# A change to a kernel

A Trainium2 kernel in raw Bass. Each change is traced through the code before it is run; then its result is given, and at the end why.

## The inputs

From the reference program:

~~~python
kernel_name = 'mk_xattn_ffn_d2_seqx_r8_3fcbf3'
~~~

The reference program's inputs, by name, type and shape:

~~~text
x: float32 [8, 128, 512]
ctx_4096: float32 [8, 128, 512]
mask_BxSxS2_bk0: bool [8, 128, 128]
L0_xattn_position_bias: float32 [32, 128, 128]
L0_xattn_ln_weight: float32 [512]
L0_xattn_w_q: float32 [4096, 512]
L0_xattn_w_k: float32 [4096, 512]
L0_xattn_w_v: float32 [4096, 512]
L0_xattn_w_out: float32 [512, 4096]
L0_ffn_weight: float32 [512, 512]
L1_xattn_Wq: float32 [512, 512]
L1_xattn_Wk: float32 [512, 128]
L1_xattn_Wv: float32 [512, 128]
L1_xattn_Wo: float32 [512, 512]
L1_ffn_lora_A: float32 [8, 16, 512]
L1_ffn_lora_B: float32 [8, 512, 16]
L1_ffn_W: float32 [512, 512]
L1_ffn_bias: float32 [512]
L1_ffn_lora_weights: float32 [8]
~~~

## The kernel

This version passes the check below. Parts that the changes do not touch are left out, as marked.

~~~python
from contextlib import ExitStack
import concourse.bass as bass
from concourse import mybir
F32 = mybir.dt.float32
F32R = mybir.dt.float32r
BF16 = mybir.dt.bfloat16
F16 = mybir.dt.float16
U8 = mybir.dt.uint8
U32 = mybir.dt.uint32
ALU = mybir.AluOpType
ACT = mybir.ActivationFunctionType
AX_X = mybir.AxisListType.X
P = 128
B = 8
TOK = B * P
D = 512
DC = D // P
H0 = 32
GH = 2
G = H0 // GH
PAIRS = B // 2
U = 2 * GH
UC = U * P
STEPS = G * PAIRS
PER_LOOP = 2 * PAIRS
LOOPS = STEPS // PER_LOOP
HALF = TOK // 2
WCOLS = DC * GH * P
# ... lines 29 to 31 left out
ROUND = 1.5 * 2.0 ** 23
# ... lines 33 to 35 left out
LORA_SCALE = 2.0
TINY = 1e-30
def wait(eng, sem, count):
    if isinstance(count, int) and count <= 0:
        return
    eng.wait_ge(sem, count)
def build_program(nc, x, ctxT, w0, pos_bias, mask, lnw, ffn_w, wq1, wkv1, wo1, lora_a,
                  lora_b, lora_w, w1T, bias1, out):
    with ExitStack() as whole:
        def sem(name):
            return whole.enter_context(nc.semaphore(name))
        def psum(name):
            return whole.enter_context(nc.psum_tensor(name, [P, UC], F32))
        def sb(name, shape, dt, stack=whole):
            return stack.enter_context(nc.sbuf_tensor(name, shape, dt))
        banks = [psum(f"bank{i}") for i in range(8)]
        pQ, pK, pV, pS, pT, pA = banks[:6]
        pY = banks[6:]
        ident = sb("ident", [P, P], F32)
        identb = sb("identb", [P, P], BF16)
        y = sb("y", [P, B, D], F32)
        cT = [sb(f"cT_{n}", [P, DC, TOK], F32R) for n in ("hi", "lo")]
        craw = sb("craw", [P, 2, DC, HALF], F32)
        wscale = sb("wscale", [P, DC], F32)
# ... lines 60 to 65 stand in the diff
        l0 = ExitStack()
        def s0(name, shape, dt):
            return sb(name, shape, dt, l0)
        wv = [wv0, [s0(f"wv1_{n}", [P, DC, GH * P], F32R) for n in ("hi", "lo")]]
# ... lines 70 to 73 left out
        raw = {m: s0(f"raw_{m}", [P, WCOLS], F32) for m in "qkvo"}
        qT = s0("qT", [P, GH, TOK], F32)
        kT = s0("kT", [P, GH, TOK], F32)
        V = s0("V", [P, B, GH * P], F32)
# ... lines 78 to 81 left out
        S = s0("S", [P, 2, GH, P], F32)
# ... lines 83 to 115 left out
        q_done, k_done, v_done = sem("q_done"), sem("k_done"), sem("v_done")
        q_out, k_out, v_out = sem("q_out"), sem("k_out"), sem("v_out")
        comb_done, sc_done, biased, maxed = sem("comb_done"), sem("sc_done"), sem("biased"), sem("maxed")
        exp_done, recip_done, rsum_done, normed = sem("exp_done"), sem("recip_done"), sem("rsum_done"), sem("normed")
        t_done, pt_out, pv_done = sem("t_done"), sem("pt_out"), sem("pv_done")
# ... lines 121 to 144 stand in the diff
        x2T = [sb(f"x2T_{n}", [P, DC, 2 * P], F32R) for n in ("hi", "lo")]
        w1s = [sb(f"l1_w_{n}", [P, DC, D], F32R) for n in ("hi", "lo")]
        q1T = [[sb(f"q1T{i}_{n}", [P, DC, 2 * P], F32R) for n in ("hi", "lo")] for i in range(2)]
        v1 = sb("v1", [P, B, P], F32)
        hC = sb("hC", [P, D], F32)
        x3T = [sb(f"x3T_{n}", [P, DC, P], F32R) for n in ("hi", "lo")]
# ... lines 151 to 153 left out
        oT = [sb(f"oT_{n}", [P, DC, P], F32R) for n in ("hi", "lo")]
# ... lines 155 to 157 left out
        kbd = [c[:, :, :].rearrange("p a n -> p (a n)").rearrange("p (s g k) -> p s g k", s=4, g=KVH) for c in cT]
        small_raw = craw[:, 0].rearrange("p c n -> p (c n)")
        wkv_raw, la, lb = small_raw[:, 0:2 * D], small_raw[:, 2 * D:3 * D], small_raw[:, 3 * D:4 * D]
# ... lines 161 to 168 stand in the diff
        kd_in = sem("kd_in0"), sem("kd_in1")
        lora_done, w1_merged, wq_chain = sem("lora_done"), sem("w1_merged"), sem("wq_chain")
        wkv_hi, wkv_split, wq1_hi, wq1_split = sem("wkv_hi"), sem("wkv_split"), sem("wq1_hi"), sem("wq1_split")
        wo1_hi, wo1_split, w1_hi, w1_split = sem("wo1_hi"), sem("wo1_split"), sem("w1_hi"), sem("w1_split")
        kv_done, k1_hi, k1_split, v1_out = sem("kv_done"), sem("k1_hi"), sem("k1_split"), sem("v1_out")
# ... lines 174 to 195 stand in the diff
                beside[UNITS * (b + 1) + i] += [item]
        for p in range(1, PAIRS):
            for i, item in ((0, ("stats", p, 0)), (1, ("quant", p)), (3, ("ffn_transpose", p)),
                            (4, ("ffn_product", 2 * p)), (4, ("ffn_product", 2 * p + 1)), (7, ("stats", p, 1)),
# ... lines 200 to 212 left out
        misc_at = {}
        all_tasks = early + plan
        stats_order = [item for item in all_tasks if item[0] == "stats"]
# ... lines 216 to 221 stand in the diff
        def stat_cols(item):
            return slice(item[1] % 2, item[1] % 2 + 1) if item[2] == 2 else slice(0, 2)
        def is_last(it):
            return isinstance(it, int) and it == LOOPS - 1
# ... lines 226 to 239 left out
        def _(sp):
# ... lines 241 to 272 left out
            def group(it, par):
# ... lines 274 to 276 left out
                if not (is_last(it) and par == 1):
# ... lines 278 to 281 left out
                    sp.dma_start(pb[1 - par][:, :, :],
                                 pos_bias[bass.ds(g + 1, 1)].rearrange("a p h k -> p (a h) k"))\
                        .then_inc(pb_in[1 - par], 16)
# ... lines 285 to 289 left out
            for par in range(2):
                group(LOOPS - 1, par)
            for w, names, landed in ((wq1, "qk", wq1_in), (wo1, "vo", wo1_in)):
# ... lines 293 to 299 stand in the diff
            sp.dma_start(biasb[:, :], bias1.partition_broadcast(P)).then_inc(bias_in, 16)
            sp.wait_ge(k1_split, 2)
            sp.wait_ge(zeroed, 1)
            for p in range(PAIRS):
                if p >= 2:
                    sp.wait_ge(s1_done, UNITS * 2 * (p - 1))
# ... lines 306 to 318 left out
        def _(pool):
# ... lines 320 to 342 left out
            def step(it, u):
# ... lines 344 to 347 left out
                pool.tensor_tensor(comb[:, :, :, :],
                                   pb[par][:, :, :].unsqueeze(1).to_broadcast([P, 2, GH, P]),
                                   mb[:, 2 * s:2 * s + 2, :].unsqueeze(2).to_broadcast([P, 2, GH, P]),
                                   ALU.add).then_inc(comb_done, 1)
            steps(pool, step)
            pool.wait_ge(q_done, STEPS)
            pool.memset(ones[:, :], 1.0).then_inc(pchain, 1)
            pool.wait_ge(wmax_done, 1)
            for c in range(DC):
                pool.tensor_tensor(wsdiag[:, c * P:(c + 1) * P], ident[:, :], wscale[:, c:c + 1].to_broadcast([P, P]),
                                   ALU.mult).then_inc(diag_done, 1)
# ... lines 359 to 365 stand in the diff
                    pool.wait_ge(pchain, 3)
                    pool.sem_inc(zeroed, 1)
                if kind == "stats":
                    n += 1
                    cols = stat_cols(item)
                    pool.wait_ge(ve1_done, n)
                    pool.tensor_tensor(rs1[item[2]][:, cols], ve1[item[2]][:, cols], mhalf[:, cols], ALU.pow)\
                        .then_inc(rs1_done, 1)
# ... lines 374 to 383 left out
        def _(act):
            def copy(dst, src, done):
                act.activation(dst, src, ACT.Copy).then_inc(done, 1)
# ... lines 387 to 427 left out
            def task(item):
                kind = item[0]
                n = item[1] if len(item) > 1 else 0
                if kind in MISC:
                    k = misc_at[item]
                    m = M[k % 2]
                if kind in ("transpose", "o_transpose"):
                    dst = oT if kind == "o_transpose" else x3T
                    w = slice(0, P)
                    if kind == "transpose" and item[2] == 2:
                        dst, w = x2T, slice((n % 2) * P, (n % 2 + 1) * P)
                    act.wait_ge(m_done, k + 1)
                    copy(dst[0][:, :, w], m[:, :].rearrange("p (c n) -> p c n", c=DC), m_hi)
                elif kind == "q_product":
                    act.wait_ge(m_done, k + 1)
# ... lines 443 to 451 stand in the diff
                    wait(act, t1_done, n - 1)
                    if n % UNITS == 0:
                        wait(act, o1_done, n // UNITS - 1)
                    for i in range(U):
                        j = n % UNITS * U + i
                        act.activation(Pr1[:, n % 2, i, :], SC[n % 2][:, i * P:(i + 1) * P], ACT.Exp,
                                       bias=nm1[:, n % 2, i:i + 1], accum_out=sum1[:, n // UNITS % 2, j:j + 1])\
                            .then_inc(exp1_done, 1)
                elif kind == "probs_t" and not copied_by_dve(n):
                    act.wait_ge(t1_done, n + 1)
                    wait(act, pv1_done, n - 1)
                    copy(PT1[:, n % 2, :], PTB[n % 2][:, :], pt1_out[n % 2])
            def step(it, u):
# ... lines 465 to 469 left out
                h, half = qk_task(u)
# ... lines 471 to 510 stand in the diff
        def _(pe):
            TERMS = [(0, 0), (0, 1), (1, 0)]
            def project(bank, w, acts, h, half, done):
                n = 0
                for a, b in TERMS:
                    for c in range(DC):
                        mm = pe.matmul(bank[:, :], w[a][:, h, c, :], acts[b][:, c, half * HALF:(half + 1) * HALF],
# ... lines 518 to 523 stand in the diff
                    (a, w), c = TERMS[k // DC], k % DC
                    b = 2 * s + i
                    mm = pe.matmul(pV[:, i * GH * P:(i + 1) * GH * P], cT[a][:, c, b * P:(b + 1) * P],
# ... lines 527 to 558 left out
            def task(item):
                kind = item[0]
                n = item[1] if len(item) > 1 else 0
                if kind in MISC:
# ... lines 563 to 571 stand in the diff
                        for c in range(DC):
                            j = i * DC + c
# ... lines 574 to 591 stand in the diff
                    for c in range(DC):
                        mm = pe.transpose(m[:, c * P:(c + 1) * P], src[:, c * P:(c + 1) * P], ident[:, :])
                    mm.then_inc(m_done, 1)
# ... lines 595 to 601 stand in the diff
                        for a, b in TERMS:
                            for c in range(DC):
                                mm = pe.matmul(m[:, i * 2 * P:(i + 1) * 2 * P], wq1s[a][:, c, oc * P:(oc + 1) * P],
                                               x2T[b][:, c, :], start=(j == 0), stop=(j == 3 * DC - 1))
                                j += 1
                    mm.then_inc(m_done, 1)
# ... lines 608 to 617 stand in the diff
                        mm = pe.matmul(SC[n % 2][:, :], q[a][:, c, (b % 2) * P:(b % 2 + 1) * P],
                                       kbd[k][:, slot, 4 * hf:4 * hf + 4, :], start=(j == 0), stop=(j == 2))
# ... lines 620 to 627 stand in the diff
                    mm.then_inc(t1_done, 1)
# ... lines 629 to 636 stand in the diff
                        g = 4 * hf + i
                        col = c * P + g * HD1
                        mm = pe.matmul(OB[b % 2][:, col:col + HD1], PT1[:, n % 2, i * P:(i + 1) * P],
                                       v1[:, b, g * HD1:(g + 1) * HD1], start=True, stop=True)
                    mm.then_inc(pv1_done, 1)
                elif kind == "o_transpose":
# ... lines 643 to 645 left out
                    mm.then_inc(m_done, 1)
                elif kind in ("wo_product", "w1_product"):
                    if kind == "wo_product":
                        src, w1, before = oT, wo1s, ("o_transpose", n)
                        pe.wait_ge(wo1_split, 2)
# ... lines 651 to 657 stand in the diff
                            mm = pe.matmul(m[:, :], src[a][:, c, :], w1[w][:, c, :], start=(j == 0), stop=(j == 3 * DC - 1))
                            j += 1
                    mm.then_inc(m_done, 1)
            def step(it, u):
                t, par, s = it * PER_LOOP + u, u // PAIRS, u % PAIRS
                g = it * 2 + par
                last = is_last(it)
                n = min(t + 2, STEPS) if isinstance(t, int) else t + 2
# ... lines 666 to 673 stand in the diff
                    b, h = 2 * s + i // GH, i % GH
                    mm = pe.matmul(pS[:, i * P:(i + 1) * P], qT[:, h, b * P:(b + 1) * P],
                                   kT[:, h, b * P:(b + 1) * P], start=True, stop=True)
                mm.then_inc(sc_done, 1)
                if not (last and u >= PER_LOOP - 2):
                    h, half = qk_task(u)
                    if s >= 2:
                        wait(pe, split["q"], 2 * (g + 1) + h + 1)
# ... lines 682 to 687 stand in the diff
                mm.then_inc(t_done, 1)
                has_v = not (last and par == 1)
                if has_v:
                    if s == 0:
# ... lines 692 to 703 stand in the diff
                for i in range(U):
                    b, h = 2 * s + i // GH, i % GH
                    mm = pe.matmul(pA[:, i * P:(i + 1) * P], V[:, b, h * P:(h + 1) * P],
                                   PT[:, i * P:(i + 1) * P], start=True, stop=True)
# ... lines 708 to 731 stand in the diff
                wait(pe, y_added, 2 * t)
                for i in range(2):
                    n = 0
                    for a, w in TERMS:
                        for h in range(GH):
                            mm = pe.matmul(pY[i][:, :], aT[a][:, i * GH + h, :], wo[par][w][:, h, :],
                                           start=(n == 0), stop=(n == 3 * GH - 1))
# ... lines 739 to 757 stand in the diff
        def _(dve):
            def sub_hi(dst, src, hi, done, n=1):
                dve.tensor_tensor(dst, src, hi.bitcast(F32), ALU.subtract).then_inc(done, n)
# ... lines 761 to 826 left out
            def round_ffn():
# ... lines 828 to 838 left out
                dve.tensor_scalar(big_raw, big_raw, ROUND, None, ALU.subtract).then_inc(wmax_done, 1)
            def add_y(o_count, s, i):
                wait(dve, o_done, o_count)
                b = 2 * s + i
                dve.tensor_tensor(y[:, b, :], pY[i][:, :], y[:, b, :], ALU.add).then_inc(y_added, 1)
            links = [0]
            def link(ins):
                links[0] += 1
# ... lines 847 to 852 stand in the diff
                if kind in MISC:
                    k = misc_at[item]
                    m = M[k % 2]
                if kind == "stats":
                    w = item[2]
                    tiles = (n,) if w == 2 else (2 * n, 2 * n + 1)
                    if w == 0:
                        dve.wait_ge(y_added, 2 * (STEPS - PAIRS + n + 1))
# ... lines 861 to 867 stand in the diff
                    dve.wait_ge(chain, links[0])
                    for b in tiles:
                        dve.bn_aggr(mv1[w][:, b % 2, :], st1[w][:, b % 2, :]).then_inc(chain, 1)
                    links[0] += len(tiles)
                    dve.wait_ge(chain, links[0])
                    cols = stat_cols(item)
                    dve.tensor_scalar(ve1[w][:, cols], mv1[w][:, cols, 1], EPS, None, ALU.add).then_inc(ve1_done, 1)
                elif kind in ("quant", "norm2", "norm3"):
                    w = ("quant", "norm2", "norm3").index(kind)
                    before = {"quant": ("stats", n, 0), "norm2": ("stats", n, 1), "norm3": ("stats", n, 2)}[kind]
                    dve.wait_ge(rs1_done, 1 + stats_order.index(before))
                    for b in ((n,) if w == 2 else (2 * n, 2 * n + 1)):
                        h = (hA[:, b % 2, :], hB[:, b % 2, :], hC[:, :])[w]
                        dve.tensor_scalar(h, y[:, b, :], mv1[w][:, b % 2, 0:1], rs1[w][:, b % 2:b % 2 + 1],
                                          ALU.subtract, ALU.mult).then_inc((chain, hB_done, hC_done)[w], 1)
                    if kind == "quant":
                        links[0] += 2
                        dve.wait_ge(chain, links[0])
# ... lines 886 to 927 stand in the diff
                    w = slice(0, P)
# ... lines 929 to 942 stand in the diff
                    dve.tensor_reduce(nm1[:, n % 2, :], SC[n % 2][:, :].rearrange("p (u k) -> p u k", u=U), AX_X,
                                      ALU.max, negate=True).then_inc(max1_done, 1)
                elif kind == "probs_t" and copied_by_dve(n):
# ... lines 946 to 948 left out
                elif kind == "o_norm":
# ... lines 950 to 952 left out
                    dve.tensor_tensor(o1[:, :].rearrange("p (h d) -> p h d", h=H1),
                                      OB[n % 2][:, :].rearrange("p (h d) -> p h d", h=H1),
# ... lines 955 to 967 stand in the diff
                last = is_last(it)
# ... lines 969 to 971 left out
                dve.tensor_tensor(S[:, :, :, :], pS[:, :].rearrange("p (b h n) -> p b h n", b=2, h=GH),
                                  comb[:, :, :, :], ALU.add).then_inc(biased, 1)
# ... lines 974 to 977 left out
                    split_more()
# ... lines 979 to 984 stand in the diff
                dve.tensor_tensor(rsum[:, :].rearrange("p (b h) -> p b h", b=2),
                                  rsum[:, :].rearrange("p (b h) -> p b h", b=2),
                                  seen[:, 2 * s:2 * s + 2].unsqueeze(2).to_broadcast([P, 2, GH]),
                                  ALU.mult).then_inc(rsum_done, 1)
                wait(dve, rsum_done, t + 1)
                dve.tensor_tensor(Pr[:, :, :], Pr[:, :, :], rsum[:, :].unsqueeze(2).to_broadcast([P, U, P]),
                                  ALU.mult).then_inc(normed, 1)
                if last and par == 1 and s == 0:
# ... lines 993 to 1001 stand in the diff
                    wait(dve, w_hi, hi_count)
                    sub_hi(flat3(dst[1]), raw[m][:, :], flat3(dst[0]), split[m])
                if s == 0 and not last:
                    wait(dve, v_done, t + 4)
                    split_whole("v", wv[par], g + 3, 6 * g + 1)
                if s in (1, 2) and not (last and par == 1):
                    h = s - 1
                    wait(dve, q_done, t + 2)
# ... lines 1010 to 1019 left out
                if s == 3 and not (last and par == 1):
                    wait(dve, o_done, t - 3)
                    split_whole("o", wo[1 - par], g + 2, (6 * g if not last else 6 * g - 1) + 6)
                wait(dve, ahi_done, t + 1)
# ... lines 1024 to 1043 stand in the diff
                task(item)
def flat3(w):
# ... lines 1046 to 1087 left out
~~~

## The check

Each version is built for the chip and then run in the instruction-level simulator with its race detector on. The run must end, and the outputs must be finite and agree with the reference within bounds. A version can fail by a data race, a semaphore race, a deadlock, NaN or inf, wrong values, a read of memory that it has not written, or a refusal by the build. The simulator fills memory that was never written with NaN and refuses most reads of bytes that still belong to an earlier tile. The race detector takes semaphore waits and drains, with what follows from them, as order. Queue order serves between TensorE's matmuls and transposes, except in the row-tile case below; on another engine it does not order a compute instruction's write after an earlier compute instruction's read, whatever the distance. It also counts as data races, when nothing orders them, two engines on one PSUM bank and 32-partition quadrant, reads included; two matmuls from different row tiles of one tiling mode into one bank and quadrant; and two Pool instructions in which different Q7 cores both read or both write the same 16 partitions, the cores being counted from each operand's start partition. A wait on an engine's compute instruction covers its earlier compute instructions. Most reads of SBUF or PSUM bytes last written under another tensor's name are refused, padding included.

## Change 1, to the kernel above

~~~diff
--- before.py
+++ after.py
@@ -60,6 +60,13 @@
         winv = sb("winv", [P, DC], F32)
         mhalf = sb("mhalf", [P, B], F32)
         loraw = sb("loraw", [P, 1], F32)
+        st1 = [sb(f"st1_{i}", [P, 2, 6], F32) for i in range(3)]
+        mv1 = [sb(f"mv1_{i}", [P, 2, 2], F32) for i in range(3)]
+        ve1 = [sb(f"ve1_{i}", [P, 2], F32) for i in range(3)]
+        rs1 = [sb(f"rs1_{i}", [P, 2], F32) for i in range(3)]
+        amax = sb("amax", [P, 2], F32)
+        ascale = sb("ascale", [P, 2], F32)
+        ainv = sb("ainv", [P, 2], F32)
         wv0 = [sb(f"wv0_{n}", [P, DC, GH * P], F32R) for n in ("hi", "lo")]
         def bank_of(b):
             return banks[3 + b % 3]
@@ -121,24 +128,17 @@
         ahi_done, a_split, o_done, y_added = sem("ahi_done"), sem("a_split"), sem("o_done"), sem("y_added")
         stored = sem("stored")
         l0.close()
-        ffnT = sb("ffnT", [P, DC, D], BF16)
-        v1T = sb("v1T", [P, TOK], F32)
+        k1T = [sb(f"k1T_{n}", [P, TOK], F32R) for n in ("hi", "lo")]
         ones = sb("ones", [P, P], F32)
         wsdiag = sb("wsdiag", [P, DC * P], F32)
-        st1 = [sb(f"st1_{i}", [P, 2, 6], F32) for i in range(3)]
-        mv1 = [sb(f"mv1_{i}", [P, 2, 2], F32) for i in range(3)]
-        ve1 = [sb(f"ve1_{i}", [P, 2], F32) for i in range(3)]
-        rs1 = [sb(f"rs1_{i}", [P, 2], F32) for i in range(3)]
-        amax = sb("amax", [P, 2], F32)
-        ascale = sb("ascale", [P, 2], F32)
-        ainv = sb("ainv", [P, 2], F32)
         wq1s = [sb(f"l1_wq_{n}", [P, DC, D], F32R) for n in ("hi", "lo")]
         hA = sb("hA", [P, 2, D], F32)
         hB = sb("hB", [P, 2, D], F32)
         xq = sb("xq", [P, 2, D], BF16)
         xqT = sb("xqT", [P, 2, DC, P], BF16)
         o16 = sb("o16", [P, 2, D], F16)
-        k1T = [sb(f"k1T_{n}", [P, TOK], F32R) for n in ("hi", "lo")]
+        ffnT = sb("ffnT", [P, DC, D], BF16)
+        v1T = sb("v1T", [P, TOK], F32)
         wsb = sb("wsb", [P, D], F32)
         biasb = sb("biasb", [P, D], F32)
         wo1s = [sb(f"l1_wo_{n}", [P, DC, D], F32R) for n in ("hi", "lo")]
@@ -161,8 +161,6 @@
         big_raw = craw[:, 1]
         wkv1s = wv[0]
         M, PTB, OB, SC = banks[0:2], banks[2:4], banks[4:6], banks[6:8]
-        LORA_BANKS = [banks[i] for i in (3, 5, 6, 7)]
-        VT_BANKS = [banks[i] for i in (2, 4)]
         ffn_in, small_in, loraw_in, bias_in = sem("ffn_in"), sem("small_in"), sem("loraw_in"), sem("bias_in")
         wq1_in, wo1_in, w1_in = sem("wq1_in"), sem("wo1_in"), sem("w1_in")
         wmax_done, chain, pchain = sem("wmax_done"), sem("chain"), sem("pchain")
@@ -174,22 +172,27 @@
         vt_done, vt_out, zeroed, lb_scaled = sem("vt_done"), sem("vt_out"), sem("zeroed"), sem("lb_scaled")
         wT_done, wT_out, wsb_done, wsb_out, diag_done = (sem("wT_done"), sem("wT_out"), sem("wsb_done"),
                                                           sem("wsb_out"), sem("diag_done"))
-        ve1_done, rs1_done, m_done, m_out, m_hi = sem("ve1_done"), sem("rs1_done"), sem("m_done"), sem("m_out"), sem("m_hi")
+        ve1_done, rs1_done, m_done, m_hi = sem("ve1_done"), sem("rs1_done"), sem("m_done"), sem("m_hi")
+        m_out = sem("m_out0"), sem("m_out1")
         xq_done, o16_done, x2_done, hB_done, hC_done = (sem("xq_done"), sem("o16_done"), sem("x2_done"), sem("hB_done"),
                                                         sem("hC_done"))
         s1_done, max1_done, exp1_done = sem("s1_done"), sem("max1_done"), sem("exp1_done")
         t1_done, pv1_done, o1_done = sem("t1_done"), sem("pv1_done"), sem("o1_done")
         pt1_out = sem("pt1_out0"), sem("pt1_out1")
         bias_added, x4_done = sem("bias_added"), sem("x4_done")
-        MISC = ("ffn_transpose", "ffn_product", "transpose", "q_product", "o_transpose", "wo_product", "w1_product")
+        MISC = ("ffn_w", "v_transpose", "lora", "ffn_transpose", "ffn_product", "transpose", "q_product", "o_transpose", "wo_product", "w1_product")
         UNITS = 2 * DC
         ALL_UNITS = UNITS * B
-        early = [("stats", 0, 0), ("quant", 0), ("ffn_transpose", 0)]
-        plan = [("ffn_product", 0), ("ffn_product", 1), ("wo_split",), ("lora",), ("stats", 0, 1), ("norm2", 0), ("transpose", 0, 2), ("transpose", 1, 2),
+        early = [("stats", 0, 0), ("quant", 0), ("ffn_w", 0), ("ffn_w", 1), ("ffn_w", 2), ("ffn_w", 3),
+                 ("ffn_transpose", 0), ("ffn_product", 0), ("ffn_product", 1), ("v_transpose", 0), ("v_transpose", 1)]
+        plan = [("wq_split", 0), ("wq_split", 1), ("stats", 0, 1), ("norm2", 0), ("transpose", 0, 2), ("transpose", 1, 2),
                 ("q_product", 0, 0), ("q_product", 0, 1), ("scores", 0), ("scores", 1), ("exps", 0)]
         beside = {n: [] for n in range(ALL_UNITS + UNITS)}
         for c in range(DC):
-            beside[c + 1] += [("w1_split", c)]
+            beside[c + 2] += [("lora", c)]
+            beside[c + 3] += [("w1_split", c)]
+        for i in range(2):
+            beside[i + 1] += [("wo_split", i)]
         for b in range(B):
             for i, item in enumerate([("o_norm", b), ("o_transpose", b), ("wo_product", b), ("stats", b, 2),
                                       ("norm3", b), ("transpose", b, 3), ("w1_product", b)]):
@@ -216,6 +219,9 @@
         for item in all_tasks:
             if item[0] in MISC:
                 misc_at[item] = len(misc_at)
+        def left(item):
+            k = misc_at[item]
+            return m_out[k % 2], k // 2 + 1
         def copied_by_dve(n):
             return n % 4 == 3
         block = whole.enter_context(nc.Block())
@@ -293,7 +299,7 @@
                 for i, m in enumerate(names):
                     sp.wait_ge(split[m], 2 * G if w is wq1 else G)
                     sp.dma_start(raw[m][:, :].rearrange("p (c n) -> p c n", c=2), w[:, 2 * i:2 * i + 2]).then_inc(landed, 16)
-            sp.wait_ge(wT_done, DC)
+            sp.wait_ge(*left(("ffn_w", DC - 1)))
             sp.dma_start(big_raw, w1T).then_inc(w1_in, 16)
             sp.wait_ge(q_done, STEPS)
             sp.wait_ge(k_done, STEPS)
@@ -359,7 +365,7 @@
             n = 0
             for item in all_tasks:
                 kind = item[0]
-                if item == plan[0]:
+                if item == ("ffn_product", 0):
                     pool.wait_ge(kv_done, 4)
                     for c in cT:
                         pool.memset(c[:, :, :].bitcast(F32), 0.0).then_inc(pchain, 1)
@@ -443,9 +449,22 @@
                     c = 2 * item[2]
                     act.activation(q1T[n % 2][0][:, c:c + 2, :], m[:, :].rearrange("p (c n) -> p c n", c=2), ACT.Copy,
                                    scale=SCALE1).then_inc(m_hi, 1)
+                elif kind == "ffn_w":
+                    act.wait_ge(m_done, k + 1)
+                    copy(ffnT[:, n, :], m[:, :], m_out[k % 2])
+                elif kind == "v_transpose":
+                    act.wait_ge(m_done, k + 1)
+                    copy(v1[:, 4 * n:4 * n + 4, :], m[:, :].rearrange("p (b n) -> p b n", b=4), m_out[k % 2])
+                elif kind == "wq_split":
+                    act.wait_ge(wq1_in, 32)
+                    act.wait_ge(q_done, STEPS)
+                    copy(wq1s[0][:, 2 * n:2 * n + 2, :], raw["qk"[n]][:, :].rearrange("p (c n) -> p c n", c=2), wq1_hi)
+                elif kind == "wo_split":
+                    act.wait_ge(wo1_in, 32)
+                    act.wait_ge(o_done, STEPS)
+                    copy(wo1s[0][:, 2 * n:2 * n + 2, :], raw["vo"[n]][:, :].rearrange("p (c n) -> p c n", c=2), wo1_hi)
                 elif kind == "w1_split":
-                    if n == 0:
-                        act.wait_ge(w1_merged, DC)
+                    act.wait_ge(w1_merged, n + 1)
                     copy(w1s[0][:, n, :], big_raw[:, n, :], w1_hi)
                 elif kind == "exps":
                     act.wait_ge(max1_done, n + 1)
@@ -471,40 +490,36 @@
                 if not (is_last(it) and u >= PER_LOOP - 2):
                     evac_qk(q_done, t + 3, pQ, qT, h, half, q_out)
                     evac_qk(k_done, t + 3, pK, kT, h, half, k_out)
+                elif s == 2:
+                    for i in range(2):
+                        act.wait_ge(kv_done, i + 3)
+                        copy(v1T[:, i * HALF:(i + 1) * HALF], banks[i][:, :], v1_out)
+                else:
+                    task(("ffn_w", 2))
+                    task(("ffn_w", 3))
                 if is_last(it) and u == PAIRS:
                     act.wait_ge(small_in, 48)
                     act.wait_ge(v_done, STEPS)
                     copy(flat3(wkv1s[0]), wkv_raw, wkv_hi)
                 wait(act, t_done, t + 1)
                 copy(PT[:, :], pT[:, :], pt_out)
-                if is_last(it) and u >= PAIRS:
-                    act.wait_ge(wT_done, s + 1)
-                    copy(ffnT[:, s, :], pS[:, :], wT_out)
                 wait(act, o_done, t)
                 wait(act, pv_done, t + 1)
                 copy(aT[0][:, :, :], pA[:, :].rearrange("p (u n) -> p u n", u=U), ahi_done)
                 if not (is_last(it) and u >= PAIRS):
                     evac_v(t + 5, s)
+                elif s < 2:
+                    act.wait_ge(kv_done, s + 1)
+                    copy(k1T[0][:, s * HALF:(s + 1) * HALF], pV[:, :], k1_hi)
+                elif s == 2:
+                    task(("ffn_w", 0))
+                    task(("ffn_w", 1))
+                    act.wait_ge(wsb_done, 1)
+                    copy(wsb[:, :], pV[:, :], wsb_out)
                 else:
-                    act.wait_ge(kv_done, s + 1)
-                    half = slice(s % 2 * HALF, (s % 2 + 1) * HALF)
-                    if s < 2:
-                        copy(v1T[:, half], pV[:, :], v1_out)
-                    else:
-                        copy(k1T[0][:, half], pV[:, :], k1_hi)
-                    if s == 2:
-                        act.wait_ge(wq1_in, 32)
-                        act.wait_ge(q_done, STEPS)
-                        for i, m in enumerate("qk"):
-                            copy(wq1s[0][:, 2 * i:2 * i + 2, :], raw[m][:, :].rearrange("p (c n) -> p c n", c=2), wq1_hi)
+                    task(("v_transpose", 0))
+                    task(("v_transpose", 1))
             steps(act, step)
-            act.wait_ge(wo1_in, 32)
-            act.wait_ge(o_done, STEPS)
-            for i, m in enumerate("vo"):
-                copy(wo1s[0][:, 2 * i:2 * i + 2, :], raw[m][:, :].rearrange("p (c n) -> p c n", c=2), wo1_hi)
-            act.wait_ge(vt_done, 2)
-            for half in range(2):
-                copy(v1[:, 4 * half:4 * half + 4, :], VT_BANKS[half][:, :].rearrange("p (b n) -> p b n", b=4), vt_out)
             for item in plan:
                 task(item)
         @block.tensor
@@ -518,6 +533,14 @@
                                        start=(n == 0), stop=(n == 3 * DC - 1))
                         n += 1
                 mm.then_inc(done, 1)
+            def project_kv(bank, cols, half):
+                n = 0
+                for a, b in TERMS:
+                    for c in range(DC):
+                        mm = pe.matmul(bank[:, :], wkv1s[a][:, c, cols], cT[b][:, c, half * HALF:(half + 1) * HALF],
+                                       start=(n == 0), stop=(n == 3 * DC - 1))
+                        n += 1
+                mm.then_inc(kv_done, 1)
             def v_part(par, s, todo):
                 for n in todo:
                     i, k = divmod(n, 3 * DC)
@@ -563,9 +586,8 @@
                     k = misc_at[item]
                     m = M[k % 2]
                     if k < 2:
-                        pe.wait_ge(q_out, STEPS)
-                        pe.wait_ge(k_out, STEPS)
-                    wait(pe, m_out, k - 1)
+                        pe.wait_ge(v1_out, k + 1)
+                    wait(pe, m_out[k % 2], k // 2)
                 if kind == "ffn_transpose":
                     pe.wait_ge(xq_done, n + 1)
                     for i in range(2):
@@ -574,18 +596,24 @@
                             mm = pe.transpose(m[:, :].bitcast(BF16)[:, j * P:(j + 1) * P], xq[:, i, c * P:(c + 1) * P], identb[:, :])
                     mm.then_inc(m_done, 1)
                 elif kind == "ffn_product":
-                    pe.wait_ge(m_out, misc_at[("ffn_transpose", n // 2)] + 1)
+                    if n == 0:
+                        pe.wait_ge(*left(("ffn_w", DC - 1)))
+                    pe.wait_ge(*left(("ffn_transpose", n // 2)))
                     for c in range(DC):
                         mm = pe.matmul(m[:, :], xqT[:, n % 2, c, :], ffnT[:, c, :], start=(c == 0), stop=(c == DC - 1))
                     mm.then_inc(m_done, 1)
+                elif kind == "ffn_w":
+                    pe.wait_ge(wmax_done, 2)
+                    for o in range(DC):
+                        mm = pe.transpose(m[:, o * P:(o + 1) * P], big_raw[:, o, n * P:(n + 1) * P], ident[:, :])
+                    mm.then_inc(m_done, 1)
+                elif kind == "v_transpose":
+                    for i in range(4):
+                        mm = pe.transpose(m[:, i * P:(i + 1) * P], v1T[:, (4 * n + i) * P:(4 * n + i + 1) * P], ident[:, :])
+                    mm.then_inc(m_done, 1)
                 elif kind == "lora":
                     pe.wait_ge(lb_scaled, 1)
-                    pe.wait_ge(wsb_out, 1)
-                    pe.wait_ge(a_split, STEPS)
-                    pe.wait_ge(y_added, 2 * STEPS)
-                    for c in range(DC):
-                        pe.matmul(LORA_BANKS[c][:, :], la[:, c * P:(c + 1) * P], lb, start=True, stop=True)\
-                            .then_inc(lora_done, 1)
+                    pe.matmul(m[:, :], la[:, n * P:(n + 1) * P], lb, start=True, stop=True).then_inc(m_done, 1)
                 elif kind == "transpose":
                     src = hB[:, n % 2, :] if item[2] == 2 else hC[:, :]
                     pe.wait_ge(hB_done if item[2] == 2 else hC_done, n + 1)
@@ -595,7 +623,7 @@
                 elif kind == "q_product":
                     if n == 0:
                         pe.wait_ge(wq1_split, 2)
-                    pe.wait_ge(m_out, misc_at[("transpose", 2 * n + 1, 2)] + 1)
+                    pe.wait_ge(*left(("transpose", 2 * n + 1, 2)))
                     for i in range(2):
                         oc = 2 * item[2] + i
                         j = 0
@@ -608,10 +636,10 @@
                 elif kind == "scores":
                     b, c, hf = n // UNITS, n // 2 % DC, n % 2
                     if n % (2 * UNITS) == 0:
-                        pe.wait_ge(m_out, misc_at[("q_product", b // 2, 1)] + 1)
+                        pe.wait_ge(*left(("q_product", b // 2, 1)))
                         pe.wait_ge(kd_in[b // 2 % 2], 16 * 2 * KVH * (b // 4 + 1))
                     if n < 2:
-                        pe.wait_ge(w1_merged, n + 3)
+                        pe.wait_ge(y_added, 2 * STEPS)
                     wait(pe, exp1_done, U * (n - 1))
                     q, slot = q1T[b // 2 % 2], b % 4
                     for j, (a, k) in enumerate(TERMS):
@@ -620,8 +648,8 @@
                     mm.then_inc(s1_done, 1)
                 elif kind == "probs_t":
                     pe.wait_ge(exp1_done, U * (n + 1))
-                    if n < 2:
-                        pe.wait_ge(vt_out if n == 0 else w1_merged, 1)
+                    if n == 0:
+                        pe.wait_ge(wsb_out, 1)
                     wait(pe, pt1_out[n % 2], n // 2)
                     for i in range(U):
                         mm = pe.transpose(PTB[n % 2][:, i * P:(i + 1) * P], Pr1[:, n % 2, i, :], ident[:, :])
@@ -629,8 +657,7 @@
                 elif kind == "pv":
                     b, c, hf = n // UNITS, n // 2 % DC, n % 2
                     if n % UNITS == 0:
-                        pe.wait_ge(vt_out, 2)
-                        pe.wait_ge(w1_merged, 2)
+                        pe.wait_ge(*left(("v_transpose", 1)))
                         wait(pe, o1_done, b - 1)
                     pe.wait_ge(pt1_out[n % 2], n // 2 + 1)
                     for i in range(U):
@@ -651,7 +678,7 @@
                     else:
                         src, w1, before = x3T, w1s, ("transpose", n, 3)
                         pe.wait_ge(w1_split, DC)
-                    pe.wait_ge(m_out, misc_at[before] + 1)
+                    pe.wait_ge(*left(before))
                     j = 0
                     for a, w in TERMS:
                         for c in range(DC):
@@ -666,8 +693,6 @@
                 wait(pe, q_out, n)
                 wait(pe, k_out, n)
                 wait(pe, biased, t)
-                if last and par == 1:
-                    wait(pe, wT_out, s)
                 if isinstance(it, int) and t == 0:
                     pe.wait_ge(x_split, B)
                 for i in range(U):
@@ -682,6 +707,15 @@
                         wait(pe, split["k"], 2 * (g + 1) + h + 1)
                     project(pQ, wq, xT, h, half, q_done)
                     project(pK, wk, cT, h, half, k_done)
+                elif s == 2:
+                    pe.wait_ge(q_out, STEPS)
+                    pe.wait_ge(k_out, STEPS)
+                    for i in range(2):
+                        project_kv(banks[i], slice(P, 2 * P), i)
+                else:
+                    for c in (2, 3):
+                        task(("ffn_w", c))
+                    task(("ffn_transpose", 0))
                 wait(pe, normed, t + 1)
                 for i in range(U):
                     mm = pe.transpose(pT[:, i * P:(i + 1) * P], Pr[:, i, :], ident[:, :])
@@ -692,12 +726,6 @@
                         wait(pe, split["v"], g + 2)
                     wait(pe, v_out, t + 4)
                     v_part(1 - par, s, range(8))
-                else:
-                    if s == 0:
-                        pe.wait_ge(wmax_done, 2)
-                    for o in range(DC):
-                        mm = pe.transpose(pS[:, o * P:(o + 1) * P], big_raw[:, o, s * P:(s + 1) * P], ident[:, :])
-                    mm.then_inc(wT_done, 1)
                 wait(pe, pt_out, t + 1)
                 wait(pe, v_out, t + 1)
                 wait(pe, a_split, t)
@@ -708,24 +736,26 @@
                 mm.then_inc(pv_done, 1)
                 if has_v:
                     v_part(1 - par, s, range(8, 6 * DC)).then_inc(v_done, 1)
-                else:
+                elif s < 2:
                     if s == 0:
                         pe.wait_ge(wkv_split, 1)
                         pe.wait_ge(v_out, STEPS)
-                    elif s < 3:
-                        pe.wait_ge(v1_out, s)
                     else:
                         pe.wait_ge(k1_split, 1)
-                    w = slice(P, 2 * P) if s < 2 else slice(0, P)
-                    n = 0
-                    for a, b in TERMS:
-                        for c in range(DC):
-                            mm = pe.matmul(pV[:, :], wkv1s[a][:, c, w], cT[b][:, c, s % 2 * HALF:(s % 2 + 1) * HALF],
-                                           start=(n == 0), stop=(n == 3 * DC - 1))
-                            n += 1
-                    mm.then_inc(kv_done, 1)
-                    if s == 3:
-                        task(("ffn_transpose", 0))
+                    project_kv(pV, slice(0, P), s)
+                elif s == 2:
+                    task(("ffn_w", 0))
+                    task(("ffn_w", 1))
+                    pe.wait_ge(k1_split, 2)
+                    pe.wait_ge(pchain, 1)
+                    pe.wait_ge(diag_done, DC)
+                    for c in range(DC):
+                        mm = pe.matmul(pV[:, c * P:(c + 1) * P], ones[:, :], wsdiag[:, c * P:(c + 1) * P],
+                                       start=True, stop=True)
+                    mm.then_inc(wsb_done, 1)
+                else:
+                    for item in early[-4:]:
+                        task(item)
                 if s == 0:
                     wait(pe, split["o"], g + 1)
                 wait(pe, a_split, t + 1)
@@ -739,19 +769,6 @@
                             n += 1
                 mm.then_inc(o_done, 1)
             steps(pe, step)
-            pe.wait_ge(wT_out, DC)
-            pe.wait_ge(pchain, 1)
-            pe.wait_ge(diag_done, DC)
-            for c in range(DC):
-                mm = pe.matmul(pS[:, c * P:(c + 1) * P], ones[:, :], wsdiag[:, c * P:(c + 1) * P], start=True, stop=True)
-            mm.then_inc(wsb_done, 1)
-            pe.wait_ge(v1_out, 2)
-            pe.wait_ge(k1_split, 2)
-            for half in range(2):
-                for i in range(4):
-                    mm = pe.transpose(VT_BANKS[half][:, i * P:(i + 1) * P], v1T[:, (4 * half + i) * P:(4 * half + i + 1) * P],
-                                      ident[:, :])
-                mm.then_inc(vt_done, 1)
             for item in plan:
                 task(item)
         @block.vector
@@ -847,6 +864,13 @@
                 ins.then_inc(chain, 1)
                 dve.wait_ge(chain, links[0])
             his = [0]
+            def quant_end(p):
+                for i in range(2):
+                    dve.tensor_scalar(hA[:, i, :], hA[:, i, :], ainv[:, i:i + 1], ROUND, ALU.mult, ALU.add)\
+                        .then_inc(chain, 1)
+                links[0] += 2
+                dve.wait_ge(chain, links[0])
+                dve.tensor_scalar(xq[:, :, :], hA[:, :, :], ROUND, None, ALU.subtract).then_inc(xq_done, 1)
             def task(item):
                 kind = item[0]
                 n = item[1] if len(item) > 1 else 0
@@ -861,7 +885,7 @@
                     elif w == 1:
                         dve.wait_ge(x2_done, 2 * n + 2)
                     else:
-                        dve.wait_ge(m_out, misc_at[("wo_product", n)] + 1)
+                        dve.wait_ge(*left(("wo_product", n)))
                     for b in tiles:
                         dve.bn_stats(st1[w][:, b % 2, :], y[:, b, :]).then_inc(chain, 1)
                     links[0] += len(tiles)
@@ -886,42 +910,36 @@
                         link(dve.tensor_reduce(amax[:, :], hA[:, :, :], AX_X, ALU.max, apply_absolute_value=True))
                         link(dve.tensor_scalar(ascale[:, :], amax[:, :], 1.0 / QMAX, TINY, ALU.mult, ALU.max))
                         link(dve.reciprocal(ainv[:, :], ascale[:, :]))
-                        for i in range(2):
-                            dve.tensor_scalar(hA[:, i, :], hA[:, i, :], ainv[:, i:i + 1], ROUND, ALU.mult, ALU.add)\
-                                .then_inc(chain, 1)
-                        links[0] += 2
-                        dve.wait_ge(chain, links[0])
-                        dve.tensor_scalar(xq[:, :, :], hA[:, :, :], ROUND, None, ALU.subtract).then_inc(xq_done, 1)
+                        if n > 0:
+                            quant_end(n)
                 elif kind == "ffn_transpose":
                     dve.wait_ge(m_done, k + 1)
-                    dve.tensor_copy(xqT[:, :, :, :].rearrange("p a b n -> p (a b n)"), m[:, :].bitcast(BF16)).then_inc(m_out, 1)
+                    dve.tensor_copy(xqT[:, :, :, :].rearrange("p a b n -> p (a b n)"), m[:, :].bitcast(BF16)).then_inc(m_out[k % 2], 1)
                 elif kind == "ffn_product":
                     if n == 0:
-                        dve.wait_ge(wsb_done, 1)
-                        dve.tensor_copy(wsb[:, :], pS[:, :]).then_inc(wsb_out, 1)
-                        dve.wait_ge(loraw_in, 16)
-                        dve.tensor_scalar(lb, lb, loraw[:, 0:1], LORA_SCALE, ALU.mult, ALU.mult).then_inc(lb_scaled, 1)
                         dve.wait_ge(wsb_out, 1)
                     dve.wait_ge(m_done, k + 1)
                     wait(dve, x2_done, n - 1)
                     dve.scalar_tensor_tensor(o16[:, n % 2, :], wsb[:, :], ascale[:, n % 2:n % 2 + 1], m[:, :],
-                                             ALU.mult, ALU.mult).then_inc(m_out, 1)
-                    dve.wait_ge(m_out, k + 1)
+                                             ALU.mult, ALU.mult).then_inc(m_out[k % 2], 1)
+                    dve.wait_ge(m_out[k % 2], k // 2 + 1)
                     dve.sem_inc(o16_done, 1)
                 elif kind == "lora":
                     dve.wait_ge(w1_in, 16)
-                    for c in range(DC):
-                        dve.wait_ge(lora_done, c + 1)
-                        dve.tensor_tensor(big_raw[:, c, :], LORA_BANKS[c][:, :], big_raw[:, c, :], ALU.add)\
-                            .then_inc(w1_merged, 1)
+                    dve.wait_ge(m_done, k + 1)
+                    dve.tensor_tensor(big_raw[:, n, :], m[:, :], big_raw[:, n, :], ALU.add).then_inc(m_out[k % 2], 1)
+                    dve.wait_ge(m_out[k % 2], k // 2 + 1)
+                    dve.sem_inc(w1_merged, 1)
                 elif kind == "w1_split":
                     dve.wait_ge(w1_hi, n + 1)
+                    dve.wait_ge(wo1_split, 2)
                     sub_hi(w1s[1][:, n, :], big_raw[:, n, :], w1s[0][:, n, :], w1_split)
-                elif kind == "wo_split":
-                    for i, r in enumerate("vo"):
-                        dve.wait_ge(wo1_hi, i + 1)
-                        sub_hi(wo1s[1][:, 2 * i:2 * i + 2, :], raw[r][:, :].rearrange("p (c n) -> p c n", c=2),
-                               wo1s[0][:, 2 * i:2 * i + 2, :], wo1_split)
+                elif kind in ("wq_split", "wo_split"):
+                    w, r, hi, done = ((wq1s, "qk", wq1_hi, wq1_split) if kind == "wq_split" else
+                                      (wo1s, "vo", wo1_hi, wo1_split))
+                    dve.wait_ge(hi, n + 1)
+                    sub_hi(w[1][:, 2 * n:2 * n + 2, :], raw[r[n]][:, :].rearrange("p (c n) -> p c n", c=2),
+                           w[0][:, 2 * n:2 * n + 2, :], done)
                 elif kind in ("transpose", "o_transpose"):
                     his[0] += 1
                     dst = oT if kind == "o_transpose" else x3T
@@ -929,14 +947,14 @@
                     if kind == "transpose" and item[2] == 2:
                         dst, w = x2T, slice((n % 2) * P, (n % 2 + 1) * P)
                     dve.wait_ge(m_hi, his[0])
-                    sub_hi(dst[1][:, :, w], m[:, :].rearrange("p (c n) -> p c n", c=DC), dst[0][:, :, w], m_out)
+                    sub_hi(dst[1][:, :, w], m[:, :].rearrange("p (c n) -> p c n", c=DC), dst[0][:, :, w], m_out[k % 2])
                 elif kind == "q_product":
                     his[0] += 1
                     dve.wait_ge(m_hi, his[0])
                     c = 2 * item[2]
                     q = q1T[n % 2]
                     dve.scalar_tensor_tensor(q[1][:, c:c + 2, :], m[:, :].rearrange("p (c n) -> p c n", c=2), SCALE1,
-                                             q[0][:, c:c + 2, :].bitcast(F32), ALU.mult, ALU.subtract).then_inc(m_out, 1)
+                                             q[0][:, c:c + 2, :].bitcast(F32), ALU.mult, ALU.subtract).then_inc(m_out[k % 2], 1)
                 elif kind == "scores":
                     dve.wait_ge(s1_done, n + 1)
                     wait(dve, exp1_done, U * (n - 1))
@@ -955,13 +973,13 @@
                                       rsum1[:, :].unsqueeze(2).to_broadcast([P, H1, HD1]), ALU.mult).then_inc(o1_done, 1)
                 elif kind == "wo_product":
                     dve.wait_ge(m_done, k + 1)
-                    dve.tensor_tensor(y[:, n, :], m[:, :], y[:, n, :], ALU.add).then_inc(m_out, 1)
+                    dve.tensor_tensor(y[:, n, :], m[:, :], y[:, n, :], ALU.add).then_inc(m_out[k % 2], 1)
                 elif kind == "w1_product":
                     dve.wait_ge(m_done, k + 1)
                     dve.wait_ge(bias_added, n + 1)
                     dve.tensor_tensor(y[:, n, :], m[:, :], y[:, n, :], ALU.add).then_inc(x4_done, 1)
                     dve.wait_ge(x4_done, n + 1)
-                    dve.sem_inc(m_out, 1)
+                    dve.sem_inc(m_out[k % 2], 1)
             def step(it, u):
                 t, par, s = it * PER_LOOP + u, u // PAIRS, u % PAIRS
                 g = it * 2 + par
@@ -979,6 +997,12 @@
                 else:
                     for i in range(2):
                         add_y(t, (s - 1) % PAIRS, i)
+                if last and par == 1 and s == 2:
+                    dve.wait_ge(q_done, STEPS)
+                    dve.wait_ge(k_done, STEPS)
+                    task(("quant", 0))
+                if last and par == 1 and s == 3:
+                    task(("ffn_transpose", 0))
                 wait(dve, exp_done, U * t + U)
                 dve.reciprocal(rsum[:, :], ssum[:, :]).then_inc(recip_done, 1)
                 wait(dve, recip_done, t + 1)
@@ -993,9 +1017,10 @@
                     dve.wait_ge(wkv_hi, 1)
                     sub_hi(flat3(wkv1s[1]), wkv_raw, flat3(wkv1s[0]), wkv_split)
                 if last and par == 1 and s == 2:
-                    dve.wait_ge(q_done, STEPS)
-                    dve.wait_ge(k_done, STEPS)
-                    task(("stats", 0, 0))
+                    quant_end(0)
+                if last and par == 1 and s == 3:
+                    dve.wait_ge(loraw_in, 16)
+                    dve.tensor_scalar(lb, lb, loraw[:, 0:1], LORA_SCALE, ALU.mult, ALU.mult).then_inc(lb_scaled, 1)
                 def split_whole(m, dst, count, hi_count):
                     wait(dve, w_in[m], 16 * count)
                     dve.tensor_copy(flat3(dst[0]), raw[m][:, :]).then_inc(w_hi, 1)
@@ -1024,20 +1049,15 @@
                 sub_hi(aT[1][:, :, :], pA[:, :].rearrange("p (u n) -> p u n", u=U), aT[0][:, :, :], a_split)
                 if isinstance(t, int) and t == 4:
                     round_ffn()
-                if last and par == 1 and s == 2:
-                    for i, m in enumerate("qk"):
-                        dve.wait_ge(wq1_hi, i + 1)
-                        sub_hi(wq1s[1][:, 2 * i:2 * i + 2, :], raw[m][:, :].rearrange("p (c n) -> p c n", c=2),
-                               wq1s[0][:, 2 * i:2 * i + 2, :], wq1_split)
-                if last and par == 1 and s >= 2:
-                    dve.wait_ge(k1_hi, s - 1)
-                    half = slice((s - 2) * HALF, (s - 1) * HALF)
+                if last and par == 1 and s < 2:
+                    dve.wait_ge(k1_hi, s + 1)
+                    half = slice(s * HALF, (s + 1) * HALF)
                     sub_hi(k1T[1][:, half], pV[:, :], k1T[0][:, half], k1_split)
-                    if s == 2:
-                        task(("quant", 0))
-                    else:
-                        task(("ffn_transpose", 0))
+                if last and par == 1 and s == 1:
+                    task(("stats", 0, 0))
             steps(dve, step)
+            task(("ffn_product", 0))
+            task(("ffn_product", 1))
             for i in range(2):
                 add_y(STEPS, PAIRS - 1, i)
             for item in plan:
~~~

### Trace

1. Hunks in order.
- Allocation: `st1`, `mv1`, `ve1`, `rs1`, `amax`, `ascale`, `ainv` leave the layer-1 overlay for permanent space. `k1T` now comes first after `l0.close()`. `ffnT` and `v1T` take its old place.
- `LORA_BANKS` and `VT_BANKS` go. `m_out` becomes two semaphores, and `left(item)` gives semaphore and count.
- `MISC`, `early`, `plan` and `beside` gain ffn_w, v_transpose, lora n, wq_split and wo_split n.
- SP: the w1T load waits on `left(("ffn_w", 3))`. Pool: zeroing of cT is keyed to `("ffn_product", 0)`.
- ACT: new task kinds. K leaves pV at s 0 and 1, V leaves banks 0 and 1 at s 2. The wsb and v1 copies move into the last steps, and the ffn_w copies are regrouped there.
- PE: `project_kv`, tasks inside s 2 and 3, wsb into pV at s 2.
- DVE: stats at s 1, quant split over s 2, ffn_transpose at s 3, products before the last `add_y`.

2. Misc numbering. `early` gives ffn_w 0..3 k=0..3, ffn_transpose k=4, ffn_product 0 and 1 k=5 and 6, v_transpose 0 and 1 k=7 and 8; the first planned transpose is k=9. PE issues ffn_w 0,1 (s 2), ffn_w 2,3 and ffn_transpose (s 3), then `early[-4:]`. Is that slice right? The last four entries are the two products and the two v_transposes, so PE order equals k order and `m_done` k+1 names the right task.

3. Counts of `m_out[k % 2]`. The waiter needs k//2, and task k-2 leaves (k-2)//2+1 = k//2. Examples: k=4 needs `m_out[0]`≥2 from ffn_w 2; k=7 needs `m_out[1]`≥3 from product 0; k=9 needs 4 from v_transpose 0. ACT and DVE both increment one semaphore. Could a wait be met by the wrong one? The PE wait before each reuse of the bank serialises successive increments, so count and task correspond. The split also keeps the two banks' evacuations on different engines apart.

4. Bank 0 and 1 handover. At s 2, PE waits `q_out` and `k_out` STEPS, then writes V there (`kv_done` 3 and 4). ACT copies to v1T with `v1_out` 1 and 2. ffn_w k<2 has `pe.wait_ge(v1_out, k + 1)`. This closes both banks, and it also orders v1T before v_transpose.

5. pV, bank 2. At s 0 PE waits `wkv_split` 1 and `v_out` STEPS, then K half 0. ACT copies at `kv_done` 1, DVE subtracts at `k1_hi` 1. s 1 waits `k1_split` 1. wsb at s 2 waits `k1_split` 2, and the ACT copy waits `wsb_done`. Later probs_t 0 writes bank 2 after `wsb_out` 1. Banks 3, 4 and 5 were drained before PE's last `normed`, `pt_out` and `a_split` waits. Banks 6 and 7 wait for `y_added` 2*STEPS before scores 0 and 1. No bank is shared unordered.

6. Deadlock at s 2. DVE's quant waits `rs1_done` 1. Pool must finish its comb steps, the diag work and the pow. The comb of t=STEPS-1 can depend at most on bias adds through STEPS-2, and DVE issues that add above the quant call. Pool's own wait lines are left out, but nothing printed in Pool's path waits for later DVE work. Statistics of pair 0 at s 1 need `y_added` 2*(STEPS-3); DVE at t=STEPS-3 has made exactly 2*(STEPS-3).

7. Deadlock at s 3. DVE waits `m_done` 5 before `exp_done`. PE's ffn_transpose needs `xq_done` 1 (`quant_end`, s 2) and ACT's ffn_w 2. ACT stands behind its exps, which need DVE's bias and max from earlier in the step. PE reaches it before `normed`. Next, v_transpose 0 needs product 0 evacuated; DVE does that after `a_split` of s 3, before `add_y(STEPS, ...)`, and so without `o_done` STEPS. ACT has written aT before waiting for `m_done` 8. The chain runs forward on every engine.

8. Overlay of k1T. wv1 hi and lo are 4*256*4 = 4096 bytes each, and k1T hi and lo are 1024*4 = 4096 each, so they coincide. wv[1] is last read for `v_done` STEPS at u=3. k1T is written after `kv_done` 1, a later PE instruction. wkv1s is wv[0], which is elsewhere. `ones` keeps its offset 8192.

9. Later overlays. wq1s starts at 10752, hA 27136, o16 ends 41472, ffnT 41472-45568, v1T 45568-49664, wsb to 51712, wo1s 53760-70144. Lines 70 to 73 are left out. Could wsb, now written at s 2, lie on `wo[1]`, still read at s 3? Before the change k1T reached beyond 49900 and was written in these steps, and biasb just above waited for `q_done` and `k_done`; with 8 KiB operand pairs the place is thus q/k storage. This inference is not fully printed.

10. v1 is now written by ACT at s 3. By sum it starts at 111104 and ends at 115200, over the end of V and perhaps 512 bytes of the tensor of line 78. V's last read is the pv matmul ahead of v_transpose in PE order; ACT waits `m_done` 8 and 9. aT is still read afterwards by `o_done`'s matmuls; whether line 78 holds it is left out, and nothing shown says so.

11. Raw buffers. x2T lies over raw q; DVE's wq_split precedes norm2, whose `hB_done` leads through PE to ACT's write. w1s hi may lie over raw v: w1_split 1 waits `w1_merged` 2, from lora 1 in `beside[3]`, behind wo_split 1 in `beside[2]`. DVE's own w1s lo writes over raw o wait `wo1_split` 2, which supplies the order that the queue does not.

12. Lora. `lb` is scaled at s 3 after `loraw_in`; the data landed before `wkv_hi`, on which DVE waited at s 0. PE waits `lb_scaled`. big_raw is reloaded after `m_out[1]`≥2, which covers all four transposes because ACT waited `m_done` 4. Each merge waits `w1_in` and its own bank before `sem_inc(w1_merged)`. Each ACT w1_split n waits n+1.

13. Operands and data. fp32 transposes write fp32 to PSUM; ACT and DVE read PSUM into SBUF, as the Trainium skill's PSUM page allows, and Pool touches none. K uses columns 0:P and V P:2P, as before. Pool zeroes cT after `kv_done` 4, after both V halves. ffn_product 0 waits `m_out[1]`≥2, which covers all of ffnT, and `m_out[0]`≥3 for xqT.

14. Space. Layer 1 plus permanent data is unchanged apart from padding; only the layer-0 total grows, by a few hundred bytes. The full total cannot be formed. One semaphore is added.

15. Weighing. No printed fault was found. The riskiest new access is ACT's v1 write at s 3 over V, closed by `act.wait_ge(m_done, k + 1)` behind the pv matmuls; next comes wsb at s 2. What is left is the unseen layer-0 layout. The forecast is a pass.

Verdict before the run: it passes the check (chance of passing: 78 in 100).

### Result

The version passed the check.

## Why change 1 passed

A near version failed with a data race:

~~~text
RaceCondition: Single-core race (core 0)
READ(l1_wq_hi) without proper synchronization with prior op WRITE(l1_wq_hi) which is Activation instruction #608, but this READ is only synchronized with Activation instructions through #605.
Prior Instruction I-987 : ACT Activation wait:S[q_done]>=64 out=[dt.float32r@l1_wq_hi_set:[[2048, 128], [1, 1024]]] in=[dt.float32@raw_q_set:[[1024, 128], [1, 1024]], 0, 1, 0] func=ActivationFunctionType.Copy  update:S[wq1_hi]++1
[cut]
~~~

From that version to this one:

~~~diff
--- before.py
+++ after.py
@@ -517,6 +517,4 @@
                     act.wait_ge(wsb_done, 1)
                     copy(wsb[:, :], pV[:, :], wsb_out)
-                    task(("wq_split", 0))
-                    task(("wq_split", 1))
                 else:
                     task(("v_transpose", 0))
@@ -935,4 +933,5 @@
                 elif kind == "w1_split":
                     dve.wait_ge(w1_hi, n + 1)
+                    dve.wait_ge(wo1_split, 2)
                     sub_hi(w1s[1][:, n, :], big_raw[:, n, :], w1s[0][:, n, :], w1_split)
                 elif kind in ("wq_split", "wo_split"):
~~~

The new schedule moves several layer-1 splits between `step` and `plan`. The easy break is the count on `wq1_hi`. In this version ACT reaches `("wq_split", 0)` and `("wq_split", 1)` only through `plan`, once each. `copy(wq1s[0][:, 2 * n:2 * n + 2, :], ..., wq1_hi)` therefore raises the semaphore to 1 and 2. DVE's `dve.wait_ge(hi, n + 1)` names exactly the copy whose half it reads, and PE follows through `pe.wait_ge(wq1_split, 2)`.

The near version also called both tasks in ACT's s 2 branch, after the `wsb` copy, while `plan` still held them. Each half was written twice and `wq1_hi` ran to 4. DVE's waits for 1 and 2 were met by the early copies, so nothing ordered its read with the second write.

The message fits: I-987 copies `raw_q` into `l1_wq_hi`, waits `q_done>=64` and increments `wq1_hi`. The reader is cut; it is likely DVE's `sub_hi` for n 0. ACT's last `aT` copy, the two `v_transpose` copies and then the `plan` copy would be #605 to #608, and DVE's `wait(dve, ahi_done, t + 1)` reaches only #605. That numbering is inferred.

The deciding rule comes from the code and the message: a count covers only the increments it needs, and a duplicated producer lies beyond it.

On a chip. No chip run of this version is shown, and a pass in the simulator leaves that open.

The trace in hindsight. The forecast was right. Steps 2 and 3, the misc numbering and the parity counts of `m_out`, carried most of the pass, and the recounted values hold: k=4 needs 2, k=7 needs 3, k=9 needs 4. Step 11 relied on DVE's `wq_split` but never counted ACT's producers of `wq1_hi`, the place where the near version broke. Steps 9 and 10 rested on the left-out layer-0 lines, step 6 on Pool's unseen waits, and step 11's overlays on the same layout. The pass settles for the checker that no reported conflict arises from `wsb`, `v1` or those overlays, and that Pool's path does not deadlock.

To carry over. When tasks move between an unrolled step and a later task list, count how often each producer runs on its engine, and check that every `wait_ge` count on its semaphore covers the last write to the bytes read.
